# A change to a kernel

A Trainium2 kernel in raw Bass. Each change is traced through the code before it is run; then its result is given, and at the end why.

## The inputs

From the reference program:

~~~python
kernel_name = 'mk_vit_tower_cls_d4_tok_img768_r4_d547cc'
~~~

The reference program's inputs, by name, type and shape:

~~~text
x: float32 [8, 3, 128, 128]
cls_tok: float32 [1, 1, 192]
L0_tok_w_patch: float32 [768, 192]
L0_tok_b_patch: float32 [192]
L0_tok_g1: float32 [192]
L0_tok_beta1: float32 [192]
L0_tok_w_qkv: float32 [192, 2304]
L0_tok_w_out: float32 [768, 192]
L0_tok_b_out: float32 [192]
L0_tok_g2: float32 [192]
L0_tok_beta2: float32 [192]
L0_tok_w_ff1: float32 [192, 768]
L0_tok_b_ff1: float32 [768]
L0_tok_w_ff2: float32 [768, 192]
L0_tok_b_ff2: float32 [192]
L0_attn_Wq: float32 [192, 768]
L0_attn_Wk: float32 [192, 768]
L0_attn_Wv: float32 [192, 384]
L0_attn_Wg: float32 [192, 384]
L0_attn_Wo: float32 [384, 192]
L0_attn_gn_weight: float32 [384]
L0_attn_gn_bias: float32 [384]
L0_ffn_router_w: float32 [16, 192]
L0_ffn_w1: float32 [192, 3072]
L0_ffn_w2: float32 [3072, 192]
L1_attn_W_Q: float32 [12, 192, 64]
L1_attn_b_Q: float32 [12, 64]
L1_attn_W_K: float32 [12, 192, 64]
L1_attn_b_K: float32 [12, 64]
L1_attn_W_V: float32 [12, 192, 64]
L1_attn_b_V: float32 [12, 64]
L1_attn_W_O: float32 [12, 64, 192]
L1_attn_b_O: float32 [192]
L1_ffn_router_w: float32 [192, 8]
L1_ffn_w1: float32 [8, 192, 768]
L1_ffn_w2: float32 [8, 768, 192]
L2_attn_w_qkv: float32 [576, 192]
L2_attn_b_qkv: float32 [576]
L2_attn_w_proj: float32 [192, 192]
L2_attn_b_proj: float32 [192]
L2_ffn_fc1_w: float32 [768, 192]
L2_ffn_fc1_b: float32 [768]
L2_ffn_fc2_w: float32 [192, 768]
L2_ffn_fc2_b: float32 [192]
L2_ffn_gate_pair: float32 [6, 2, 192]
L2_ffn_atom_in_w: float32 [5, 768, 192]
L2_ffn_atom_in_b: float32 [5, 768]
L2_ffn_atom_out_w: float32 [5, 192, 768]
L2_ffn_atom_out_b: float32 [5, 192]
L2_ffn_balance_bias: float32 [6, 2]
L3_attn_w_q: float32 [8, 192, 96]
L3_attn_w_k: float32 [8, 192, 96]
L3_attn_w_v: float32 [8, 192, 96]
L3_attn_w_o: float32 [8, 96, 192]
L3_attn_rel_emb: float32 [8, 199, 96, 1]
L3_ffn_slots: float32 [64, 192]
L3_ffn_scale: float32 [64]
L3_ffn_fc1_weight: float32 [64, 192, 768]
L3_ffn_fc1_bias: float32 [64, 768]
L3_ffn_fc2_weight: float32 [64, 768, 192]
L3_ffn_fc2_bias: float32 [64, 192]
L3_ffn_norm_weight: float32 [192]
~~~

## The kernel

This version passes the check below. Parts that the changes do not touch are left out, as marked.

~~~python
from contextlib import ExitStack
import numpy as np
import concourse.bass as bass
from concourse import mybir
F32 = mybir.dt.float32
BF16 = mybir.dt.bfloat16
I32 = mybir.dt.int32
ALU = mybir.AluOpType
ACT = mybir.ActivationFunctionType
AX = mybir.AxisListType
B = 8
PATCHES = 64
T = PATCHES + 1
N = B * T
HALF = N // 2
D = 192
KC, KP = 2, 96
MLP = 768
HC = MLP // 128
SLOTS = 64
# ... lines 21 to 24 left out
ENTRY_TOK = 0
ENTRY_MOE0 = 1
ENTRY_MOE1 = ENTRY_MOE0 + 4
# ... lines 28 to 34 stand in the diff
    b_patch=2, cls=2, g1=2, beta1=2, g2=2, beta2=2, tok_b_out=2, tok_b_ff1=6, tok_b_ff2=2,
    gn_w=3, gn_b=3, router0=KC * E0, b_q=6, b_k=6, b_o=2, router1=KC * E1,
    b_qkv=9, b_proj=2, fc1_b=6, fc2_b=2, gate_pair=KC * 2 * NCLS, balance=2 * NCLS,
    atom_in_b=ATOMS * HC, atom_out_b=2 * KC * NCLS,
    norm_w=2, slots=D, slot_scale=1, slot_b1=SLOTS * HC, slot_b2=KC * SLOTS,
)
PACKS = dict(
    tok=dict(w_patch=6 * D, wq=KC * 768, wk=KC * 768, wv=KC * 768, wo=6 * D),
    ret=dict(wq=KC * 768, wk=KC * 768, wv=KC * 384, wg=KC * 384, wo=3 * D,
             cos_q=T, sin_q=T, cos_k=T, sin_k=T, mask=6 * T, perm=128),
    rope=dict(wq=KC * 768, wk=KC * 768, wv=KC * 768, wo=6 * D, b_v=768,
              cos=T, sin=T, causal=T, perm=128),
    quant=dict(w_qkv=9 * D, w_proj=KC * 384),
    rel=dict(wq=KC * 768, wk=KC * 768, wv=KC * 768, wo=8 * D, emb=12 * 96, flip=T),
)
def offsets(fields):
    at, out = 0, {}
# ... lines 52 to 55 left out
LAST = 99
class Signal:
    def __init__(self, sem):
        self.sem, self.base, self.total = sem, 0, 0
    def take(self, total):
        part = Signal(self.sem)
        part.base, part.total = self.base, total
        self.base += total
        return part
    def at(self, n):
        assert 1 <= n <= self.total, (n, self.total)
        return self.sem, self.base + n
class Order:
    def __init__(self, sem):
        self.sem, self.n = sem, 0
    def settle(self, eng, ins):
        self.n += 1
        ins.then_inc(self.sem, 1)
        eng.wait_ge(self.sem, self.n)
class Env:
# ... lines 76 to 81 stand in the diff
        ap = ap.unsqueeze(1)
    return ap.to_broadcast(list(shape))
def norm_stage(e, gamma=None, beta=None, center=True):
    h, xc, sq, xn, std = e.h, e.xc, e.sq, e.xn, e.std
    h_ready = e.h_ready
# ... lines 87 to 90 left out
    def tensor(pe):
        for r in h_ready:
# ... lines 93 to 120 left out
    def scalar(act):
        act.wait_ge(*xc_ready.at(1))
        act.activation(sq[:, :, :], xc[:, :, :], ACT.Square).then_inc(sq_ready.sem, 1)
        act.wait_ge(*var_ps.at(1))
        act.activation(halves(std[:, :]), e.ps[0:KP, 2:4, 0:HALF], ACT.Sqrt, bias=e.eps[0:KP, :],
                       scale=1.0 / D).then_inc(std_ready.sem, 1)
    e.add(tensor=tensor, vector=vector, scalar=scalar)
def project_stage(e, units, ready, pack=None):
# ... lines 129 to 135 left out
        for i, (rows, parts, _, _) in enumerate(units):
# ... lines 137 to 143 left out
    def scalar(act):
        for i in range(0, n, 2):
            rows, _, dst, bias = units[i]
            act.wait_ge(*ps_ready.at(i + 1))
            act.activation(halves(dst), e.ps[0:rows, 2 * (i % 4):2 * (i % 4) + 2, 0:HALF], ACT.Identity,
                           bias=0.0 if bias is None else bias).then_inc(by_act.sem, 1)
    def vector(dve):
        for i in range(1, n, 2):
            rows, _, dst, bias = units[i]
# ... lines 153 to 156 left out
            else:
                dve.tensor_scalar(halves(dst), src, bias, None, ALU.add).then_inc(by_dve.sem, 1)
    e.add(tensor=tensor, scalar=scalar, vector=vector)
def rotate_stage(e, units, perm, ready):
# ... lines 161 to 188 left out
    def scalar(act):
        for i in range(n):
# ... lines 191 to 194 left out
            bias = units[i][1]
            act.activation(halves(x[:, i % 2, :]), e.ps[:, 2 * (i % 2):2 * (i % 2) + 2, 0:HALF], ACT.Identity,
                           bias=0.0 if bias is None else bias).then_inc(x_sb.sem, 1)
# ... lines 198 to 218 left out
    e.add(tensor=tensor, scalar=scalar, gpsimd=gpsimd, vector=vector)
def attention_stage(e, kind, wv, ready, q_of, k_of, heads, dv, scale, t0=0, b_v=None, causal=None, bias=None,
# ... lines 221 to 251 left out
    def tensor(pe):
# ... lines 253 to 282 left out
        def outputs(b):
# ... lines 284 to 287 left out
            for i in range(hh):
                for par in range(2):
                    h = 2 * i + par
                    rows = slice(64 * par, 64 * par + 64) if paired else slice(0, dv)
# ... lines 292 to 302 left out
    def scalar(act):
        def values(b):
# ... lines 305 to 309 left out
            if b_v is None:
                act.activation(dst, src, ACT.Copy).then_inc(v_sb.sem, 1)
# ... lines 312 to 407 left out
    e.add(tensor=tensor, scalar=scalar, gpsimd=gpsimd, vector=vector)
def out_stage(e, parts, ready, bias=None):
# ... lines 410 to 427 left out
    e.add(tensor=tensor, vector=vector)
    e.h_ready = [added.at(1)]
def ffn_stage(e, first, entries, func, bias=None, out_bias=None, expert_of=None, ready=(), add=None):
    n = entries * HC
    up_ps, acted = e.sig["ffn_up"].take(n), e.sig["ffn_act"].take(n)
    gated = e.sig["ffn_gated"].take(n) if expert_of else None
    down, added = e.sig["ffn_down"].take(n), e.sig["h_ready"].take(1)
# ... lines 435 to 439 left out
    def tensor(pe):
# ... lines 441 to 443 left out
        def up(c):
            entry = first + c // HC
            if c % HC == 0:
                pe.wait_ge(e.up_loaded[entry % RING], 16 * (entry // RING + 1))
            if c >= 2:
                pe.wait_ge(*acted.at(c - 1))
            w = e.w_up[:, entry % RING, :].rearrange("p (k n) -> p k n", k=KC)
            for u in range(2):
                for k in range(KC):
                    last = pe.matmul(e.ps[:, 2 * (c % 2) + u, 0:HALF], w[:, k, 128 * (c % HC):128 * (c % HC) + 128],
                                     halves(e.xn[:, k, :])[:, u, :], start=(k == 0), stop=(k == KC - 1))
            last.then_inc(up_ps.sem, 1)
        def dn(c):
            entry = first + c // HC
            if c % HC == 0:
                pe.wait_ge(e.down_loaded[entry % RING], 16 * (entry // RING + 1))
            pe.wait_ge(*hidden_ready.at(c + 1))
            w = e.w_down[:, entry % RING, :].rearrange("p (c n) -> p c n", c=HC)
            for j in range(KC):
                for u in range(2):
                    last = pe.matmul(e.ps[0:KP, 4 + 2 * j + u, 0:HALF], w[:, c % HC, KP * j:KP * j + KP],
                                     halves(e.hid[:, c % 3, :])[:, u, :], start=(c == 0), stop=(c == n - 1))
            last.then_inc(down.sem, 1)
# ... lines 467 to 471 left out
    def scalar(act):
        for c in range(n):
            act.wait_ge(*up_ps.at(c + 1))
            if c >= 3:
                act.wait_ge(*down.at(c - 2))
            act.activation(halves(e.hid[:, c % 3, :]), e.ps[:, 2 * (c % 2):2 * (c % 2) + 2, 0:HALF], func,
                           bias=0.0 if bias is None else bias[:, c:c + 1]).then_inc(acted.sem, 1)
    def vector(dve):
        if expert_of:
            for c in range(n):
                dve.wait_ge(*acted.at(c + 1))
                dve.tensor_tensor(e.hid[:, c % 3, :], e.hid[:, c % 3, :], e.gates[:, expert_of(c), :], ALU.mult)\
                   .then_inc(gated.sem, 1)
        dve.wait_ge(*down.at(n))
# ... lines 486 to 494 left out
    e.add(tensor=tensor, scalar=scalar, vector=vector)
    e.h_ready = [added.at(1)]
# ... lines 497 to 548 left out
    e.add(tensor=tensor, scalar=scalar, vector=vector)
def build(nc, a, scratch, out):
    e = Env()
    e.scratch = scratch
    with ExitStack() as ctx:
        def sb(name, shape, dt=F32):
            return ctx.enter_context(nc.sbuf_tensor(name, shape, dt))
        def sem(name):
            return ctx.enter_context(nc.semaphore(name))
        res_at, res_n = offsets(RESIDENT)
        pack_at = {k: offsets(v) for k, v in PACKS.items()}
        res = sb("resident_sb", [128, res_n])
        pack_buf = [sb("pack_a", [128, max(pack_at[k][1] for k in ("tok", "rope", "rel"))]),
                    sb("pack_b", [128, max(pack_at[k][1] for k in ("ret", "quant"))])]
        def field(name, rows=128):
            at, n = res_at[name]
            return res[0:rows, at:at + n]
        def packed(stage, name, rows=128):
            at, n = pack_at[stage][0][name]
# ... lines 568 to 575 stand in the diff
        e.qT, e.kT, e.oT = big
        e.big = big
        work = sb("work", [128, 4680])
        e.work = work
        def part(at, rows, shape):
            n = 1
            for s in shape:
                n *= s
            names = " ".join(f"d{i}" for i in range(len(shape)))
            return work[0:rows, at:at + n].rearrange(f"p ({names}) -> p {names}",
                                                     **{f"d{i}": s for i, s in enumerate(shape)})
        e.part = part
        e.z = part(0, T, [2, 2, 390])
        e.pt = part(1560, T, [2, 2, 390])
        e.vb = part(3120, T, [2, 768])
# ... lines 591 to 595 left out
        e.mx, e.rs = sb("row_max", [T, 2, 6]), sb("row_sum", [T, 2, 2, 6])
        e.rt_p, e.rt_left = sb("rt_p", [T, B, E0]), sb("rt_left", [T, B, E0])
        e.rt_m8, e.rt_sum = sb("rt_m8", [T, B, 8]), sb("rt_sum", [T, B])
        e.eps = sb("eps", [128, 1])
        e.qs, e.qs2, e.qi = sb("q_scalars", [128, 64]), sb("q_scalars2", [128, 8]), sb("q_int", [128, 1], I32)[:, :]
        e.mx12, e.fi = sb("q_rows", [T, 2, 4, PADC]), sb("q_rows_int", [T, 4, PADC], I32)
        e.v16 = sb("q_values", [T, 768], BF16)
        e.emb_sum = sb("emb_sum", [86, 12])
        e.ps = ctx.enter_context(nc.psum_tensor("ps", [128, 8, 512], F32))
        names = """mean_ps xc_ready sq_ready var_ps std_ready xn_ready proj_ps proj_by_act proj_by_dve
            rot_ps rot_x rot_swapped rot_cosed rot_sined rot_turned
            att_v_ps att_v_sb att_s_ps att_s_read att_z att_p att_r att_pn att_pt_ps att_pt_sb att_o_ps att_o_sb
            att_fill out_ps h_ready ffn_up ffn_act ffn_gated ffn_down
            rt_ps rt_z rt_p rt_g rt_rep_ps rt_rep_sb""".split() + EXTRA_SIGNALS
        e.sig = {n: Signal(sem(n)) for n in names}
# ... lines 611 to 616 stand in the diff
        e.down_loaded = [sem(f"down_loaded{i}") for i in range(RING)]
        e.up_used, e.down_used = [], []
        progs = dict(tensor=[], vector=[], scalar=[], gpsimd=[], sync=[])
        def add(**k):
            for name, f in k.items():
                progs[name].append(f)
        e.add = add
        e.a = a
        e.nc = nc
        e.sem = sem
        e.sb = sb
        stages = ALL_STAGES[:LAST]
        def first_scalar(act):
            act.dma_start(pack_buf[1][:, 0:pack_at["ret"][1]], a["pack_ret"]).then_inc(e.pack_loaded[1], 16)
# ... lines 631 to 638 left out
        add(scalar=first_scalar, vector=first_vector, tensor=first_tensor, gpsimd=first_gpsimd)
        e.pack_uses = [1, 1]
        e.pack_buf, e.pack_at = pack_buf, pack_at
        e.h_ready = None
        for s in stages:
            s(e)
        h_ready = e.h_ready
        block = ctx.enter_context(nc.Block())
        @block.sync
        def _(sp):
# ... lines 649 to 655 stand in the diff
                if i >= RING:
                    sp.wait_ge(*e.down_used[i - RING])
                sp.dma_start(e.w_down[:, i % RING, :], a["ffn_down"][i]).then_inc(e.down_loaded[i % RING], 16)
            for f in progs["sync"]:
                f(sp)
            for r in h_ready:
                sp.wait_ge(*r)
            for slot in range(2):
                sp.wait_ge(e.pack_loaded[slot], 16 * e.pack_uses[slot])
            sp.dma_start(out, e.h[:, :, :]).then_inc(e.out_stored, 16)
            sp.wait_ge(e.out_stored, 16)
# ... lines 667 to 690 left out
    e.add(scalar=scalar)
def kc(ap, width):
    return lambda k, lo=0, hi=width: ap[:, k * width + lo:k * width + hi]
# ... lines 694 to 706 left out
    e.h_ready = e.projected
# ... lines 708 to 724 left out
    def add(dve, added):
        for j in range(KC):
            last = dve.scalar_tensor_tensor(
                out=halves(e.h[:, j, :]), in0=e.ps[0:KP, 4 + 2 * j:6 + 2 * j, 0:HALF],
                scalar=e.field("tok_b_ff2")[0:KP, j:j + 1], in1=halves(e.h[:, j, :]), op0=ALU.add, op1=ALU.add)
        e.dve_order.settle(dve, last)
        hv = e.h[:, :, :].rearrange("p k (b t) -> p k b t", t=T)
        dve.tensor_copy(hv[:, :, :, 0], e.field("cls", KP).unsqueeze(2).to_broadcast([KP, KC, B]))\
           .then_inc(added.sem, 1)
# ... lines 734 to 794 left out
    e.add(tensor=tensor, scalar=scalar, vector=vector)
# ... lines 796 to 829 left out
    ffn_stage(e, ENTRY_MOE1, E1, ACT.Gelu, expert_of=lambda c: c // HC, ready=[e.gated])
# ... lines 831 to 833 left out
def stage_quant(e):
# ... lines 835 to 838 left out
    at = [e.pack_at["quant"][1]]
    def ints(rows, n):
        lo = at[0]
# ... lines 842 to 858 left out
    s_att, negx0, x15, invx0, tmpi, half = col1(53), col1(54), col1(55), col1(56), col1(57), col1(58)
    pre, s_ctx, ratio_c = col1(59), col1(60), col1(61)
# ... lines 861 to 867 left out
    def w_vector(dve):
# ... lines 869 to 887 left out
        dve.tensor_copy(wpT, ps16(3)[:, 0:PADC * D]).then_inc(wT_sb.sem, 1)
# ... lines 889 to 906 left out
    e.add(vector=w_vector, tensor=w_tensor)
    norm_stage(e)
    x_ready = e.xn_ready
    def peak_gpsimd(i):
        def gpsimd(pool):
            pool.wait_ge(*peak.at(i))
            pool.partition_all_reduce(red, mx1, 128, bass.bass_isa.ReduceOp.max).then_inc(peaked.sem, 1)
        return gpsimd
    def x_vector(dve):
# ... lines 916 to 923 left out
        round16(dve, x_int.rearrange("p (k n) -> p k n", k=KC), e.xc[:, :, :]).then_inc(xint_ready.sem, 1)
# ... lines 925 to 928 left out
        dve.tensor_copy(half, s_x).then_inc(bint_ready.sem, 1)
    bint_ready = e.sig["q_bint"].take(1)
    e.add(vector=x_vector, gpsimd=peak_gpsimd(1))
# ... lines 932 to 961 left out
    e.add(vector=r_vector, gpsimd=peak_gpsimd(2))
# ... lines 963 to 1013 left out
    def scalar(act):
        act.wait_ge(*q16_ready.at(1))
        for b in range(B):
# ... lines 1017 to 1022 left out
            act.activation(r_, r_, ACT.Identity, bias=negx0[0:T, :], scale=0.5).then_inc(sg["v"].sem, 1)
# ... lines 1024 to 1079 left out
    e.add(tensor=tensor, scalar=scalar, gpsimd=gpsimd, vector=vector)
    c16_ready = e.sig["q_c16"].take(1)
    def c_vector(dve):
# ... lines 1083 to 1097 left out
        for j in range(KC):
            last = dve.tensor_scalar(halves(e.xc[:, j, :]), e.ps[0:KP, 2 * j:2 * j + 2, 0:HALF],
                                     bint_p[:, j:j + 1], out_s[:, j:j + 1], ALU.add, ALU.mult)
        dve_do(dve, last)
        dve.tensor_tensor(e.h[:, :, :], e.h[:, :, :], e.xc[:, :, :], ALU.add).then_inc(added.sem, 1)
    out_ps, added = e.sig["out_ps"].take(1), e.sig["h_ready"].take(1)
    def c_tensor(pe):
# ... lines 1105 to 1107 left out
                for c in range(PADC):
                    last = pe.matmul(e.ps[0:KP, 2 * j + u, 0:HALF], wpT[:, KP * (KC * c + j):KP * (KC * c + j) + KP],
                                     ctx16[:, c, u * HALF:(u + 1) * HALF], start=(c == 0), stop=(c == PADC - 1))
# ... lines 1111 to 1116 stand in the diff
    R = 2
    do = lambda dve, ins: e.dve_order.settle(dve, ins)
    cl = e.part(1600, KP, [KC, NCLS, B])
    prod = e.part(1700, KP, [KC, R, NCLS, B])
    c2 = e.part(1900, KP, [KC, NC_TOK])
    gw = e.field("gate_pair", KP).rearrange("p (k r n) -> p k r n", k=KC, r=R)
    gw2 = e.part(2000, KP, [KC, R * NCLS])
    lens = e.part(2030, 128, [NC_TOK + R * NCLS])
    lg = e.part(2100, 128, [R, NCLS, B])
    m = e.part(2200, 128, [NCLS, B])
    gate = e.part(2300, 128, [R, NCLS, B])
    H = [e.part(2400 + 288 * r, 128, [HC, NCLS, B]) for r in range(R)]
    pre = [e.part(3000 + 288 * i, 128, [HC, NCLS, B]) for i in range(2)]
    res = [e.part(3600 + 96 * r, KP, [KC, NCLS, B]) for r in range(R)]
# ... lines 1131 to 1136 left out
        for src, lo, n in ((prod.rearrange("p k r n b -> p k (r n b)"), 0, 96), (c2, 96, 48), (gw2, 144, 12)):
# ... lines 1138 to 1174 left out
    e.add(tensor=g_tensor, scalar=g_scalar, vector=g_vector)
# ... lines 1176 to 1184 left out
    up, pre_ready, acted = e.sig["a_up"].take(ATOMS), e.sig["a_pre"].take(ATOMS), e.sig["a_act"].take(ATOMS)
    down, added = e.sig["a_down"].take(ATOMS), e.sig["h_ready"].take(1)
# ... lines 1187 to 1190 left out
    def tensor(pe):
        for a in range(ATOMS):
            entry = ENTRY_ATOM + a
            pe.wait_ge(e.up_loaded[entry % RING], 16 * (entry // RING + 1))
# ... lines 1195 to 1201 left out
            last.then_inc(up.sem, 1)
        pe.wait_ge(*acted.at(ATOMS))
        for a in range(ATOMS):
            entry = ENTRY_ATOM + a
            pe.wait_ge(e.down_loaded[entry % RING], 16 * (entry // RING + 1))
# ... lines 1207 to 1213 left out
            last.then_inc(down.sem, 1)
    def scalar(act):
        for a in range(ATOMS):
            act.wait_ge(*pre_ready.at(a + 1))
            route = 0 if a < 3 else 1
            act.activation(H[route][:, :, classes(a), :], pre[a % 2][:, :, classes(a), :], ACT.Gelu)\
               .then_inc(acted.sem, 1)
    def vector(dve):
        bias = e.field("atom_in_b").rearrange("p (a c) -> p a c", a=ATOMS)
        for a in range(ATOMS):
            dve.wait_ge(*up.at(a + 1))
            if a >= 2:
                dve.wait_ge(*acted.at(a - 1))
# ... lines 1227 to 1230 left out
        dve.wait_ge(*down.at(ATOMS))
# ... lines 1232 to 1239 left out
    e.add(tensor=tensor, scalar=scalar, vector=vector)
    e.h_ready = [added.at(1)]
def stage_rel_attn(e):
# ... lines 1243 to 1246 left out
    bias = e.zf[0:T, :, 0:4 * T]
# ... lines 1248 to 1258 left out
    def b_scalar(act):
# ... lines 1260 to 1264 left out
        act.dma_start(hankel, bass.AP(e.scratch.tensor, 0, [[1, T], [W, 8], [1, T]])).then_inc(e.hankel_loaded, 16)
# ... lines 1266 to 1272 left out
    e.add(vector=b_vector, scalar=b_scalar, tensor=b_tensor)
# ... lines 1274 to 1278 left out
    attention_stage(e, "biased", lambda k, g: wv(k, 384 * g, 384 * g + 384), e.projected,
                    attn_qk(e.qT, 96), attn_qk(e.kT, 96), 8, 96, 96 ** -0.5, bias=bias)
    wo = e.packed("rel", "wo", 96).rearrange("p (h n) -> p h n", h=8)
    out_stage(e, [((lambda j, c=c: wo[:, c, KP * j:KP * j + KP]), (lambda u, c=c: halves(e.oT[0:96, c, :])[:, u, :]))
                  for c in range(8)], [e.attended])
def stage_slots(e):
    norm_stage(e)
# ... lines 1286 to 1292 stand in the diff
    dispT = e.big[1][0:T, 2, 0:S * B].rearrange("p (b s) -> p b s", b=B)
    combT = e.big[1][0:S, 3, :].rearrange("p (b t) -> p b t", b=B)
    xrow = e.big[1][0:T, 4:7, :].rearrange("p c n -> p (c n)")[:, 0:B * D]
    yrow = e.big[2][0:S, 0:3, :].rearrange("p c n -> p (c n)")[:, 0:B * D]
# ... lines 1297 to 1303 stand in the diff
    def ones_sum(pe, src, bank):
        for u in range(2):
            for k in range(KC):
# ... lines 1307 to 1309 left out
    def tensor(pe):
        pe.wait_ge(*s["slr"].at(1))
        for k in range(KC):
            last = pe.transpose(e.ps[0:KP, 7, k * S:k * S + S], sl[:, k * KP:(k + 1) * KP], e.ident[0:S, 0:S])
# ... lines 1314 to 1319 left out
        for b in range(B):
            for k in range(KC):
                last = pe.transpose(e.ps[0:T, 4 + b // 2, (b % 2) * D + k * KP:(b % 2) * D + k * KP + KP],
                                    xr[:, k, b * T:b * T + T], e.ident[0:KP, 0:KP])
        pe.wait_ge(*s["tok"].at(1))
        for u in range(2):
            for k in range(KC):
                pe.matmul(e.ps[0:S, u, 0:HALF], slT[:, k, :], halves(tok[:, k, :])[:, u, :],
                          start=(k == 0), stop=(k == KC - 1))
        for b in range(B):
            for k in range(KC):
                last = pe.matmul(e.ps[0:T, 2, b * S:b * S + S], tok[:, k, b * T:b * T + T], slT[:, k, :],
# ... lines 1332 to 1334 left out
        for b in range(B):
            pe.transpose(e.ps[0:T, 3, b * S:b * S + S], disp[:, b, :], e.ident[0:S, 0:S])
        for b in range(B):
# ... lines 1338 to 1346 stand in the diff
        act.wait_ge(*s["sl2"].at(1))
        act.activation(sn[:, 1:2], sn[:, 0:1], ACT.Sqrt).then_inc(s["sln"].sem, 1)
        act.wait_ge(*x_ready)
        act.activation(e.sq[:, :, :], e.xn[:, :, :], ACT.Square).then_inc(s["ms_sq"].sem, 1)
        act.wait_ge(*s["ms_ps"].at(1))
        act.activation(halves(e.std[:, :]), e.ps[0:KP, 0:2, 0:HALF], ACT.Sqrt, bias=e.eps[0:KP, :], scale=1.0 / D)\
# ... lines 1353 to 1360 left out
    def vector(dve):
# ... lines 1362 to 1382 left out
        dve.tensor_tensor(tok, xr, e.std[:, :].unsqueeze(1).to_broadcast([KP, KC, N]), ALU.mult).then_inc(s["tok"].sem, 1)
# ... lines 1384 to 1389 left out
        dve.tensor_tensor(disp.rearrange("p (u b) t -> p u b t", u=2), lgd,
                          md.rearrange("p (u b) -> p u b", u=2).unsqueeze(3).to_broadcast([S, 2, B // 2, T]),
                          ALU.subtract)
        dve.tensor_tensor(comb, lgc, mc.unsqueeze(2).to_broadcast([T, B, S]), ALU.subtract).then_inc(s["z"].sem, 1)
        dve.tensor_copy(xrow.rearrange("p (q n) -> p q n", q=4), e.ps[0:T, 4:8, 0:2 * D])
# ... lines 1395 to 1399 left out
        dve.tensor_tensor(disp, disp, sd.unsqueeze(2).to_broadcast([S, B, T]), ALU.mult)
        dve.tensor_tensor(comb, comb, sc.unsqueeze(2).to_broadcast([T, B, S]), ALU.mult).then_inc(s["w"].sem, 1)
        dve.wait_ge(*s["t_ps"].at(1))
# ... lines 1403 to 1508 stand in the diff
                                    y2[:, k, :, b], e.ident[0:KP, 0:KP])
        last.then_inc(turned.sem, 1)
        pe.wait_ge(*rows_sb.at(1))
        for j in range(KC):
            for b in range(B):
                last = pe.matmul(e.ps[0:KP, 4 + 2 * j + b // 4, (b % 4) * T:(b % 4) * T + T],
                                 yrow[:, b * D + j * KP:b * D + j * KP + KP], combT[:, b, :], start=True, stop=True)
        last.then_inc(out_ps.sem, 1)
    def o_vector(dve):
        dve.wait_ge(*turned.at(1))
        dve.tensor_copy(yrow.rearrange("p (q n) -> p q n", q=4), e.ps[0:S, 0:4, 0:2 * D]).then_inc(rows_sb.sem, 1)
        dve.wait_ge(*out_ps.at(1))
        for j in range(KC):
            last = dve.tensor_tensor(halves(e.h[:, j, :]), e.ps[0:KP, 4 + 2 * j:6 + 2 * j, 0:HALF],
                                     halves(e.h[:, j, :]), ALU.add)
# ... lines 1524 to 1537 stand in the diff
    at, n = offsets(fields)
    out = np.zeros((128, n), np.float32)
    for name, v in values.items():
        lo, width = at[name]
        v = v.reshape(v.shape[0], -1)
        assert v.shape[1] == width, (name, v.shape, width)
        out[0:v.shape[0], lo:lo + width] = v
    assert set(values) == set(fields), set(fields) ^ set(values)
    return out
def constant_tables():
    f = np.float32
    pos = np.arange(T, dtype=f)
    half = 64
    inv = f(1.0) / f(10000.0) ** (np.arange(half, dtype=f) / f(half))
# ... lines 1552 to 1574 left out
def host_layout(i):
    i = {k: np.asarray(v) for k, v in i.items()}
    c = constant_tables()
    def rows(w, p=KP):
# ... lines 1579 to 1593 left out
    a["resident"] = pack_fields(RESIDENT, dict(
        ones=np.ones((128, 128)), ident=np.eye(128), group_ones=c["group_ones"],
        b_patch=col(i["L0_tok_b_patch"], KP), cls=col(i["cls_tok"].reshape(-1), KP),
# ... lines 1597 to 1600 left out
        router0=rows(i["L0_ffn_router_w"].T), b_q=col(i["L1_attn_b_Q"][:, rope].reshape(-1), 128),
        b_k=col(i["L1_attn_b_K"][:, rope].reshape(-1), 128), b_o=col(i["L1_attn_b_O"], KP),
        router1=rows(i["L1_ffn_router_w"]), b_qkv=col(padded_b.reshape(-1), 128),
        b_proj=col(i["L2_attn_b_proj"], KP), fc1_b=col(i["L2_ffn_fc1_b"], 128), fc2_b=col(i["L2_ffn_fc2_b"], KP),
        gate_pair=i["L2_ffn_gate_pair"].reshape(NCLS, 2, KC, KP).transpose(3, 2, 1, 0),
        balance=np.broadcast_to(i["L2_ffn_balance_bias"].T.reshape(1, 2 * NCLS), (128, 2 * NCLS)),
# ... lines 1607 to 1613 stand in the diff
        w_patch=rows(i["L0_tok_w_patch"], 128), wq=rows(wqkv[:, 0:768]), wk=rows(wqkv[:, 768:1536]),
        wv=rows(wqkv[:, 1536:]), wo=rows(i["L0_tok_w_out"], 128)))
    a["pack_ret"] = pack_fields(PACKS["ret"], dict(
        wq=rows(i["L0_attn_Wq"]), wk=rows(i["L0_attn_Wk"]), wv=rows(i["L0_attn_Wv"]), wg=rows(i["L0_attn_Wg"]),
        wo=rows(i["L0_attn_Wo"], 128), cos_q=c["cos_q"], sin_q=c["sin_q"], cos_k=c["cos_k"], sin_k=c["sin_k"],
        mask=c["mask"], perm=c["swap64"]))
    a["pack_rope"] = pack_fields(PACKS["rope"], dict(
        wq=rows(heads(i["L1_attn_W_Q"][:, :, rope])), wk=rows(heads(i["L1_attn_W_K"][:, :, rope])),
        wv=rows(heads(i["L1_attn_W_V"])), wo=rows(i["L1_attn_W_O"].reshape(768, D), 128),
        b_v=np.broadcast_to(i["L1_attn_b_V"].reshape(1, 768), (T, 768)), cos=c["cos"], sin=c["sin"],
        causal=c["causal"], perm=c["swap32"]))
    a["pack_quant"] = pack_fields(PACKS["quant"], dict(
        w_qkv=rows(padded.reshape(9 * 128, D), 128), w_proj=rows(padded_p.reshape(D, 384))))
    a["pack_rel"] = pack_fields(PACKS["rel"], dict(
        wq=rows(heads(i["L3_attn_w_q"])), wk=rows(heads(i["L3_attn_w_k"])), wv=rows(heads(i["L3_attn_w_v"])),
        wo=i["L3_attn_w_o"].transpose(1, 0, 2), emb=emb, flip=np.eye(T)[::-1]))
    x = i["x"].reshape(B, 3, 8, 16, 8, 16).transpose(3, 5, 1, 0, 2, 4).reshape(768, B, PATCHES)
    full = np.zeros((768, B, T), np.float32)
# ... lines 1632 to 1642 stand in the diff
    from concourse.bass_utils import run_bass_kernel_spmd
    arrays = host_layout(inputs)
    nc = bacc.Bacc("TRN2", target_bir_lowering=False, num_devices=1)
# ... lines 1646 to 1651 left out
    return np.ascontiguousarray(got.transpose(2, 1, 0).reshape(B, T, D))
~~~

## The check

Each version is built for the chip and then run in the instruction-level simulator with its race detector on. The run must end, and the outputs must be finite and agree with the reference within bounds. A version can fail by a data race, a semaphore race, a deadlock, NaN or inf, wrong values, a read of memory that it has not written, or a refusal by the build. The simulator fills memory that was never written with NaN and refuses most reads of bytes that still belong to an earlier tile.

## Change 1, to the kernel above

~~~diff
--- before.py
+++ after.py
@@ -28,7 +28,8 @@
 ENTRY_FC = ENTRY_MOE1 + E1
 ENTRY_ATOM = ENTRY_FC + 1
 ENTRY_SLOT = ENTRY_ATOM + ATOMS
-ENTRIES = ENTRY_SLOT + SLOTS
+ENTRIES = ENTRY_SLOT
+UNIT = 3 * MLP
 RING = 4
 RESIDENT = dict(
     ones=128, ident=128, group_ones=128,
@@ -76,6 +77,8 @@
     pass
 def halves(ap):
     return ap.rearrange("p (u n) -> p u n", u=2)
+def strided(ap, offset, *dims):
+    return bass.AP(ap.tensor, ap.offset + offset, [list(ap.ap[0])] + [list(d) for d in dims])
 def over_images(table, shape):
     ap = table
     for _ in shape[1:-1]:
@@ -568,8 +571,12 @@
             return pack_buf[("tok", "ret", "rope", "quant", "rel").index(stage) % 2][0:rows, at:at + n]
         e.field, e.packed = field, packed
         e.ones, e.ident = field("ones"), field("ident")
-        e.w_up = sb("w_up", [KP, RING, KC * MLP])
+        w_up = sb("w_up", [128, RING, KC * MLP])
+        e.w_up = w_up[0:KP, :, :]
         e.w_down = sb("w_down", [128, RING, HC * D])
+        flat = [w_up[:, :, :].rearrange("p r n -> p (r n)"), e.w_down[:, :, :].rearrange("p r n -> p (r n)"),
+                pack_buf[1], pack_buf[0]]
+        e.slot_places = [f[:, UNIT * p:UNIT * p + UNIT] for f in flat for p in range(2)]
         e.h, e.xn, e.xc, e.sq = (sb(n, [KP, KC, N]) for n in ("h", "xn", "xc", "sq"))
         e.std = sb("std", [KP, N])
         big = [sb(n, [128, 8, N]) for n in ("q_or_gates", "k_or_gates", "o_or_patches")]
@@ -611,6 +618,7 @@
         e.dve_order, e.act_order, e.pool_order = Order(sem("dve_order")), Order(sem("act_order")), Order(sem("pool_order"))
         e.res_loaded, e.out_stored = sem("res_loaded"), sem("out_stored")
         e.x_loaded = sem("x_loaded")
+        e.slot_zeroed, e.slot_loaded = sem("slot_zeroed"), [sem(f"slot_loaded{n}") for n in range(8)]
         e.scratch_written, e.hankel_loaded = sem("scratch_written"), sem("hankel_loaded")
         e.pack_loaded = [sem("pack_a_loaded"), sem("pack_b_loaded")]
         e.up_loaded = [sem(f"up_loaded{i}") for i in range(RING)]
@@ -649,7 +657,7 @@
             sp.dma_start(res[:, :], a["resident"]).then_inc(e.res_loaded, 16)
             sp.dma_start(e.oT[:, 0:6, :], a["patches"]).then_inc(e.x_loaded, 16)
             sp.dma_start(pack_buf[0][:, 0:pack_at["tok"][1]], a["pack_tok"]).then_inc(e.pack_loaded[0], 16)
-            for i in range(min(len(e.up_used) + (RING if SLOT_STAGES else 0), ENTRIES)):
+            for i in range(len(e.up_used)):
                 if i >= RING:
                     sp.wait_ge(*e.up_used[i - RING])
                 sp.dma_start(e.w_up[:, i % RING, :], a["ffn_up"][i]).then_inc(e.up_loaded[i % RING], 16)
@@ -1111,6 +1119,7 @@
         last.then_inc(out_ps.sem, 1)
     e.add(vector=c_vector, gpsimd=peak_gpsimd(3), tensor=c_tensor)
     e.h_ready = [added.at(1)]
+    e.pack_b_free = e.h_ready
 def stage_routes(e):
     norm_stage(e)
     x_ready = e.xn_ready
@@ -1286,7 +1295,7 @@
     do = lambda dve, ins: e.dve_order.settle(dve, ins)
     S = SLOTS
     xr, tok = e.big[0][0:KP, 0:2, :], e.big[0][0:KP, 2:4, :]
-    yT = e.big[0][0:KP, 4:6, 0:S * B].rearrange("p k (s b) -> p k s b", b=B)
+    ytop, ybot = e.big[0][:, 4, 0:S * B], e.big[0][:, 5, 0:S * B // 2]
     y2 = e.big[0][0:KP, 6:8, 0:S * B].rearrange("p k (s b) -> p k s b", b=B)
     disp = e.big[1][0:S, 0, :].rearrange("p (b t) -> p b t", b=B)
     comb = e.big[1][0:T, 1, 0:S * B].rearrange("p (b s) -> p b s", b=B)
@@ -1297,7 +1306,6 @@
     sl, sl2, slT = e.part(0, S, [D]), e.part(192, S, [D]), e.part(384, KP, [KC, S])
     sn = e.part(520, S, [2])
     mb, sb_ = e.part(530, T, [2, B]), e.part(550, T, [2, B])
-    hb, hg = e.part(600, 128, [2, HC, B]), e.part(700, 128, [2, HC, B])
     names = "sl2 sln slr slt_ps slt_sb ms_sq ms_ps ms_std xr l_sq l_ps l_n tok lg_ps z p w t_ps t_sb y_ps y_sb".split()
     s = {n: e.sig["so_" + n].take(1) for n in names}
     x_ready = e.xn_ready
@@ -1338,9 +1346,9 @@
             last = pe.transpose(e.ps[0:S, b // 4, (b % 4) * T:(b % 4) * T + T], comb[:, b, :], e.ident[0:T, 0:T])
         last.then_inc(s["t_ps"].sem, 1)
         pe.wait_ge(*s["t_sb"].at(1))
-        for k in range(KC):
+        for lo, m in ((0, 128), (128, 64)):
             for b in range(B):
-                last = pe.matmul(e.ps[0:KP, 4 + k, b * S:b * S + S], xrow[:, b * D + k * KP:b * D + k * KP + KP],
+                last = pe.matmul(e.ps[0:m, 4 + lo // 128, b * S:b * S + S], xrow[:, b * D + lo:b * D + lo + m],
                                  dispT[:, b, :], start=True, stop=True)
         last.then_inc(s["y_ps"].sem, 1)
     def scalar(act):
@@ -1403,106 +1411,174 @@
         dve.tensor_copy(combT.rearrange("p (u b) t -> p u b t", u=2), e.ps[0:S, 0:2, 0:HALF].rearrange("p u (b t) -> p u b t", t=T))
         dve.tensor_copy(dispT, e.ps[0:T, 3, 0:S * B].rearrange("p (b s) -> p b s", b=B)).then_inc(s["t_sb"].sem, 1)
         dve.wait_ge(*s["y_ps"].at(1))
-        for k in range(KC):
-            last = dve.tensor_copy(yT[:, k], e.ps[0:KP, 4 + k, 0:S * B].rearrange("p (b s) -> p s b", b=B))
+        dve.tensor_copy(ytop.rearrange("p (s b) -> p s b", b=B), e.ps[:, 4, 0:S * B].rearrange("p (b s) -> p s b", b=B))
+        for half in range(2):
+            last = dve.tensor_copy(ybot[64 * half:64 * half + 64].rearrange("p (s b) -> p s b", b=B),
+                                   e.ps[0:64, 5, 0:S * B].rearrange("p (b s o) -> p o s b", b=B, o=2)[:, half])
         last.then_inc(s["y_sb"].sem, 1)
     e.add(tensor=tensor, scalar=scalar, vector=vector)
-    up, pre, acted = e.sig["sl_up"], e.sig["sl_pre"], e.sig["sl_act"]
-    down, out = e.sig["sl_down"], e.sig["sl_out"]
-    place = lambda u: (ENTRY_SLOT + u) % RING
-    loads = lambda u: (ENTRY_SLOT + u) // RING
-    GROUPS = SLOTS // RING
-    b1 = e.field("slot_b1").rearrange("p (s c) -> p s c", c=HC)
+    GS = 4
+    GR = GS * B
+    GROUPS = S // GS
+    sig = {n: e.sig["sl_" + n] for n in "stat up h turn1 pre act down y turn2 out".split()}
+    place = e.slot_places
+    b1 = e.field("slot_b1").rearrange("p (c s) -> p c s", c=HC)
     b2 = e.field("slot_b2", KP).rearrange("p (k s) -> p k s", k=KC)
-    def grouped(eng, body, last_body=None):
-        body(0)
-        with eng.Fori(1, GROUPS - 1) as i:
-            body(i)
-        (last_body or body)(GROUPS - 1)
-    def looped(i):
-        return not isinstance(i, int)
+    stat = e.part(600, 128, [2, 6, GR])
+    gel = e.part(1000, 128, [2, GS, HC, GR])
+    preb = e.part(2600, 128, [2, HC * GR])
+    hrow = e.part(3000, GR, [2, MLP])
+    yo = e.xc[0:GR, 0, 0:2 * D].rearrange("p (t n) -> p t n", t=2)
+    freed = list(e.h_ready)
+    def turns(eng, body):
+        body(0, False)
+        with eng.Fori(1, GROUPS // 2 - 1) as i:
+            body(i, False)
+        body(GROUPS // 2 - 1, True)
+    def since(eng, signal, n):
+        if not isinstance(n, int) or n > 0:
+            eng.wait_ge(signal.sem, n)
+    def slot_gpsimd(pool):
+        pool.memset(stat, 0.0)
+        pool.memset(gel, 0.0).then_inc(e.slot_zeroed, 1)
+        pool.wait_ge(e.slot_zeroed, 1)
+        pool.wait_ge(*s["y_sb"].at(1))
+        def body(i, final):
+            for v in range(2):
+                g = 2 * i + v
+                since(pool, sig["up"], 2 * g - 2)
+                f = stat[:, v].rearrange("p m r -> p (m r)")
+                pool.tensor_copy(strided(f, 0, [40, GS], [1, B]), ytop[:, bass.ds(g * GR, GR)].rearrange("p (u b) -> p u b", b=B))
+                for half in range(2):
+                    rows = slice(64 * half, 64 * half + 64)
+                    last = pool.tensor_copy(strided(f[rows], GS * GR + half * B, [48, 2], [1, B]),
+                                            ybot[rows, bass.ds(g * 2 * B, 2 * B)].rearrange("p (u b) -> p u b", b=B))
+                last.then_inc(sig["stat"].sem, 1)
+        turns(pool, body)
     def slot_tensor(pe):
-        pe.wait_ge(*s["y_sb"].at(1))
-        def do_up(i, u):
-            if looped(i) or RING * i + u >= 2:
-                pe.wait_ge(pre.sem, RING * i + u - 1)
-            p = place(u)
-            pe.wait_ge(e.up_loaded[p], 16 * (i + loads(u) + 1))
-            w = e.w_up[:, p, :].rearrange("p (k n) -> p k n", k=KC)
-            y = e.big[0][0:KP, 4:6, bass.ds((RING * i + u) * B, B)]
+        def up(i, v, p):
+            g = 2 * i + v
+            if p == 0:
+                pe.wait_ge(sig["stat"].sem, g + 1)
+                since(pe, sig["h"], g - 1)
+            pe.wait_ge(e.slot_loaded[4 * v + p], 16 * (i + 1))
+            w = place[4 * v + p].rearrange("p (m n) -> p m n", m=3)
+            for m, part in enumerate((2 * p, 2 * p + 1, GS + p)):
+                for n in range(2):
+                    last = pe.matmul(e.ps[0:GR, 2 * v + n, 0:384], stat[:, v, part, :], w[:, m, 384 * n:384 * n + 384],
+                                     start=(p == 0 and m == 0), stop=(p == 1 and m == 2))
+            last.then_inc(sig["up"].sem, 1)
+        def turn1(i, v):
+            g = 2 * i + v
+            pe.wait_ge(sig["h"].sem, g + 1)
+            since(pe, sig["pre"], g)
             for c in range(HC):
-                for k in range(KC):
-                    last = pe.matmul(e.ps[:, u % 2, B * c:B * c + B], w[:, k, 128 * c:128 * c + 128], y[:, k, :],
-                                     start=(k == 0), stop=(k == KC - 1))
-            last.then_inc(up.sem, 1)
-        def do_down(i, u):
-            p = place(u)
-            pe.wait_ge(e.down_loaded[p], 16 * (i + loads(u) + 1))
-            pe.wait_ge(acted.sem, RING * i + u + 1)
-            if looped(i) or RING * i + u >= 2:
-                pe.wait_ge(out.sem, RING * i + u - 1)
-            w = e.w_down[:, p, :].rearrange("p (c n) -> p c n", c=HC)
-            for j in range(KC):
-                for c in range(HC):
-                    last = pe.matmul(e.ps[0:KP, 2 + u % 2, B * j:B * j + B], w[:, c, KP * j:KP * j + KP],
-                                     hg[:, u % 2, c, :], start=(c == 0), stop=(c == HC - 1))
-            last.then_inc(down.sem, 1)
-        def body(i, final=False):
-            for u in range(RING):
-                if u + 1 < RING:
-                    do_up(i, u + 1)
-                elif not final:
-                    do_up(i + 1, 0)
-                do_down(i, u)
-        do_up(0, 0)
-        grouped(pe, body, lambda i: body(i, True))
+                last = pe.matmul(e.ps[:, 4, GR * c:GR * c + GR], hrow[:, v, 128 * c:128 * c + 128],
+                                 e.ident[0:GR, 0:GR], start=True, stop=True)
+            last.then_inc(sig["turn1"].sem, 1)
+        def dn(i, v):
+            g = 2 * i + v
+            pe.wait_ge(sig["act"].sem, g + 1)
+            since(pe, sig["y"], g - 1)
+            for p in range(2):
+                pe.wait_ge(e.slot_loaded[4 * v + 2 + p], 16 * (i + 1))
+                w = place[4 * v + 2 + p].rearrange("p (u c n) -> p u c n", u=2, c=HC)
+                for u in range(2):
+                    for c in range(HC):
+                        last = pe.matmul(e.ps[0:GR, 5 + v, 0:D], gel[:, v, 2 * p + u, c, :], w[:, u, c, :],
+                                         start=(p == 0 and u == 0 and c == 0), stop=(p == 1 and u == 1 and c == HC - 1))
+                last.then_inc(sig["down"].sem, 1)
+        def turn2(i, v):
+            g = 2 * i + v
+            pe.wait_ge(sig["y"].sem, g + 1)
+            since(pe, sig["out"], g)
+            for k in range(KC):
+                last = pe.matmul(e.ps[0:KP, 7, GR * k:GR * k + GR], yo[:, v, KP * k:KP * k + KP],
+                                 e.ident[0:GR, 0:GR], start=True, stop=True)
+            last.then_inc(sig["turn2"].sem, 1)
+        def body(i, final):
+            for v in range(2):
+                nxt = (i, 1) if v == 0 else (i + 1, 0)
+                more = v == 0 or not final
+                if more:
+                    up(*nxt, 0)
+                turn1(i, v)
+                if v == 1:
+                    turn2(i, 0)
+                elif not isinstance(i, int) or i != 0:
+                    turn2(i - 1, 1)
+                if more:
+                    up(*nxt, 1)
+                dn(i, v)
+        up(0, 0, 0)
+        up(0, 0, 1)
+        turns(pe, body)
+        turn2(GROUPS // 2 - 1, 1)
     def slot_scalar(act):
-        def body(i):
-            for u in range(RING):
-                act.wait_ge(pre.sem, RING * i + u + 1)
-                if looped(i) or RING * i + u >= 2:
-                    act.wait_ge(down.sem, RING * i + u - 1)
-                act.activation(hg[:, u % 2], hb[:, u % 2], ACT.Gelu).then_inc(acted.sem, 1)
-        grouped(act, body)
+        def body(i, final):
+            for v in range(2):
+                g = 2 * i + v
+                act.wait_ge(sig["up"].sem, 2 * g + 2)
+                since(act, sig["turn1"], g - 1)
+                act.activation(hrow[:, v].rearrange("p (n m) -> p n m", n=2), e.ps[0:GR, 2 * v:2 * v + 2, 0:384],
+                               ACT.Copy).then_inc(sig["h"].sem, 1)
+                act.wait_ge(sig["pre"].sem, g + 1)
+                since(act, sig["down"], 2 * g - 2)
+                out = strided(gel[:, v].rearrange("p u c r -> p (u c r)"), 0, [GR, HC], [HC * GR + B, GS], [1, B])
+                act.activation(out, preb[:, v].rearrange("p (c u b) -> p c u b", c=HC, u=GS), ACT.Gelu)\
+                   .then_inc(sig["act"].sem, 1)
+        act.wait_ge(e.slot_zeroed, 1)
+        turns(act, body)
     def slot_vector(dve):
-        def do_pre(i, u):
-            dve.wait_ge(up.sem, RING * i + u + 1)
-            if looped(i) or RING * i + u >= 2:
-                dve.wait_ge(acted.sem, RING * i + u - 1)
-            bias = b1[:, bass.ds(RING * i + u, 1), :].rearrange("p s c -> p (s c)").unsqueeze(2)
-            dve.tensor_tensor(hb[:, u % 2], e.ps[:, u % 2, 0:HC * B].rearrange("p (c b) -> p c b", b=B),
-                              bias.to_broadcast([128, HC, B]), ALU.add).then_inc(pre.sem, 1)
-        def do_out(i, u):
-            dve.wait_ge(down.sem, RING * i + u + 1)
-            bias = b2[:, :, bass.ds(RING * i + u, 1)]
-            dve.tensor_tensor(e.big[0][0:KP, 6:8, bass.ds((RING * i + u) * B, B)],
-                              e.ps[0:KP, 2 + u % 2, 0:KC * B].rearrange("p (k b) -> p k b", b=B),
-                              bias.to_broadcast([KP, KC, B]), ALU.add).then_inc(out.sem, 1)
-        def body(i, final=False):
-            for u in range(RING):
-                if u + 1 < RING:
-                    do_pre(i, u + 1)
-                elif not final:
-                    do_pre(i + 1, 0)
-                do_out(i, u)
-        do_pre(0, 0)
-        grouped(dve, body, lambda i: body(i, True))
+        def out(i, v):
+            g = 2 * i + v
+            dve.wait_ge(sig["turn2"].sem, g + 1)
+            bias = b2[:, :, bass.ds(g * GS, GS)].unsqueeze(3).to_broadcast([KP, KC, GS, B])
+            dve.tensor_tensor(e.big[0][0:KP, 6:8, bass.ds(g * GR, GR)].rearrange("p k (u b) -> p k u b", b=B),
+                              e.ps[0:KP, 7, 0:KC * GR].rearrange("p (k u b) -> p k u b", k=KC, b=B), bias, ALU.add)\
+               .then_inc(sig["out"].sem, 1)
+        def body(i, final):
+            for v in range(2):
+                g = 2 * i + v
+                dve.wait_ge(sig["turn1"].sem, g + 1)
+                since(dve, sig["act"], g - 1)
+                bias = b1[:, :, bass.ds(g * GS, GS)].unsqueeze(3).to_broadcast([128, HC, GS, B])
+                dve.tensor_tensor(preb[:, v].rearrange("p (c u b) -> p c u b", c=HC, u=GS),
+                                  e.ps[:, 4, 0:HC * GR].rearrange("p (c u b) -> p c u b", c=HC, u=GS), bias, ALU.add)\
+                   .then_inc(sig["pre"].sem, 1)
+                if v == 1:
+                    out(i, 0)
+                elif not isinstance(i, int) or i != 0:
+                    out(i - 1, 1)
+                dve.wait_ge(sig["down"].sem, 2 * g + 2)
+                since(dve, sig["turn2"], g - 1)
+                dve.tensor_copy(yo[:, v, :], e.ps[0:GR, 5 + v, 0:D]).then_inc(sig["y"].sem, 1)
+        turns(dve, body)
+        out(GROUPS // 2 - 1, 1)
     def slot_sync(sp):
-        def body(i):
-            for u in range(RING):
-                p = place(u)
-                sp.wait_ge(up.sem, RING * i + u + 1)
-                sp.dma_start(e.w_up[:, p, :], e.a["ffn_up"][ENTRY_SLOT + RING * (i + 1) + u]).then_inc(e.up_loaded[p], 16)
-                sp.wait_ge(down.sem, RING * i + u + 1)
-                sp.dma_start(e.w_down[:, p, :], e.a["ffn_down"][ENTRY_SLOT + RING * (i + 1) + u])\
-                  .then_inc(e.down_loaded[p], 16)
-        with sp.Fori(0, GROUPS - 1) as i:
-            body(i)
-    e.add(tensor=slot_tensor, scalar=slot_scalar, vector=slot_vector, sync=slot_sync)
+        for n in range(2 * GS):
+            if n == 0:
+                sp.wait_ge(*e.up_used[-1])
+            if n == 2:
+                sp.wait_ge(*e.down_used[-1])
+            if n == 4:
+                for r in e.pack_b_free:
+                    sp.wait_ge(*r)
+            if n == 6:
+                for r in freed:
+                    sp.wait_ge(*r)
+            sp.dma_start(place[n], e.a["slot_w"][n]).then_inc(e.slot_loaded[n], 16)
+        with sp.Fori(0, GROUPS // 2 - 1) as i:
+            for v in range(2):
+                for p in range(4):
+                    n = 4 * v + p
+                    sp.wait_ge(sig["up" if p < 2 else "down"].sem, 2 * (2 * i + v) + p % 2 + 1)
+                    sp.dma_start(place[n], e.a["slot_w"][8 * (i + 1) + n]).then_inc(e.slot_loaded[n], 16)
+    e.add(gpsimd=slot_gpsimd, tensor=slot_tensor, scalar=slot_scalar, vector=slot_vector, sync=slot_sync)
     turned, rows_sb = e.sig["so_yr_ps"].take(1), e.sig["so_yr_sb"].take(1)
     out_ps, added = e.sig["out_ps"].take(1), e.sig["h_ready"].take(1)
     def o_tensor(pe):
-        pe.wait_ge(out.sem, SLOTS)
+        pe.wait_ge(e.sig["sl_out"].sem, GROUPS)
         for b in range(B):
             for k in range(KC):
                 last = pe.transpose(e.ps[0:S, b // 2, (b % 2) * D + k * KP:(b % 2) * D + k * KP + KP],
@@ -1524,14 +1600,13 @@
         last.then_inc(added.sem, 1)
     e.add(tensor=o_tensor, vector=o_vector)
     e.h_ready = [added.at(1)]
-SLOT_STAGES = LAST >= 11
 EXTRA_SIGNALS = """gn_sums gn_ps gn_sq gn_silu gn_cent gn_std gn_done
     q_wint q_wt_ps q_wt_sb q_peak q_peaked q_xint q_bint q_q16 q_c16
     q_s_ps q_x q_f2 q_q q_pw q_r q_v q_e16 q_eT_ps q_eT_sb q_v_ps q_v_sb q_o_ps q_o_sb
     g_sq g_dots g_lens g_z g_p a_up a_pre a_act a_down rb_sum rb_flip rb_sb
     so_sl2 so_sln so_slr so_slt_ps so_slt_sb so_ms_sq so_ms_ps so_ms_std so_xr so_l_sq so_l_ps so_l_n so_tok
     so_lg_ps so_z so_p so_w so_t_ps so_t_sb so_y_ps so_y_sb so_yr_ps so_yr_sb
-    sl_up sl_pre sl_act sl_down sl_out""".split()
+    sl_stat sl_up sl_h sl_turn1 sl_pre sl_act sl_down sl_y sl_turn2 sl_out""".split()
 ALL_STAGES = [stage_embed, stage_tok_attn, stage_tok_ffn, stage_retention, stage_moe0, stage_rope_attn, stage_moe1,
               stage_quant, stage_routes, stage_rel_attn, stage_slots]
 def pack_fields(fields, values):
@@ -1607,7 +1682,7 @@
         atom_in_b=i["L2_ffn_atom_in_b"].reshape(ATOMS, HC, 128).transpose(2, 0, 1),
         atom_out_b=i["L2_ffn_atom_out_b"][dst].reshape(NCLS, 2, KC, KP).transpose(3, 1, 2, 0),
         norm_w=col(i["L3_ffn_norm_weight"], KP), slots=i["L3_ffn_slots"], slot_scale=i["L3_ffn_scale"][:, None],
-        slot_b1=i["L3_ffn_fc1_bias"].reshape(SLOTS, HC, 128).transpose(2, 0, 1),
+        slot_b1=i["L3_ffn_fc1_bias"].reshape(SLOTS, HC, 128).transpose(2, 1, 0),
         slot_b2=i["L3_ffn_fc2_bias"].reshape(SLOTS, KC, KP).transpose(2, 1, 0)))
     wqkv = i["L0_tok_w_qkv"]
     a["pack_tok"] = pack_fields(PACKS["tok"], dict(
@@ -1632,11 +1707,17 @@
     full[:, :, 1:] = x
     a["patches"] = np.ascontiguousarray(rows(full.reshape(768, N), 128))
     ups = [i["L0_tok_w_ff1"]] + [i["L0_ffn_w1"][:, 768 * n:768 * n + 768] for n in range(4)] + list(i["L1_ffn_w1"]) + \
-        [i["L2_ffn_fc1_w"].T] + [w.T for w in i["L2_ffn_atom_in_w"]] + list(i["L3_ffn_fc1_weight"])
+        [i["L2_ffn_fc1_w"].T] + [w.T for w in i["L2_ffn_atom_in_w"]]
     downs = [i["L0_tok_w_ff2"]] + [i["L0_ffn_w2"][768 * n:768 * n + 768] for n in range(4)] + list(i["L1_ffn_w2"]) + \
-        [i["L2_ffn_fc2_w"].T] + [w.T for w in i["L2_ffn_atom_out_w"]] + list(i["L3_ffn_fc2_weight"])
+        [i["L2_ffn_fc2_w"].T] + [w.T for w in i["L2_ffn_atom_out_w"]]
     a["ffn_up"] = np.stack([rows(w).reshape(KP, KC * MLP) for w in ups])
     a["ffn_down"] = np.stack([rows(w, 128).reshape(128, HC * D) for w in downs])
+    w1 = i["L3_ffn_fc1_weight"].reshape(SLOTS // 2, 2, D, MLP)
+    top = w1[:, :, 0:128].transpose(0, 2, 1, 3).reshape(SLOTS // 2, 128, 2 * MLP)
+    up = np.concatenate([top, w1[:, :, 128:].reshape(SLOTS // 2, 128, MLP)], axis=2)
+    down = i["L3_ffn_fc2_weight"].reshape(SLOTS // 2, 2, HC, 128, D).transpose(0, 3, 1, 2, 4)
+    a["slot_w"] = np.stack([up.reshape(-1, 2, 128, UNIT), down.reshape(-1, 2, 128, UNIT)], axis=1)\
+        .reshape(-1, 128, UNIT)
     return {k: np.ascontiguousarray(v) for k, v in a.items()}
 def kernel(**inputs):
     import concourse.bacc as bacc
~~~

### Trace

1. The hunks in order.
- Constants: `ENTRIES` stops before the slots, and `UNIT` = 3*768 = 2304.
- `strided` builds a hand-made AP.
- `w_up` grows to 128 rows. `slot_places` cuts two 2304-column places each from w_up, w_down, pack_b and pack_a.
- New semaphores: `slot_zeroed` and eight `slot_loaded`.
- The sync preload runs over `len(e.up_used)` only.
- stage_quant sets `pack_b_free`.
- stage_slots: y becomes `ytop`/`ybot` in big[0] planes 4 and 5; the matmuls use banks 4 and 5 with 128 and 64 rows.
- The per-slot loop becomes 16 groups of 4 slots over Pool, PE, ACT, DVE and SP. It uses work columns 600 to 4536, `xc`, and banks 0 to 7.
- Signal names, the `slot_b1` layout and host array `slot_w` change.

2. Place sizes. pack "ret" is 3072+1536+576+260+390+128 = 5962 and "tok" is 6912, so both buffers hold 4608. w_up has 4*1536 = 6144 columns; w_down has 4*6*192 = 4608, exactly two units. Only w_up's partition count grows. The slices fit.

3. Host layout. `up` is [32, 128, 2304]: top of slot 2p, top of slot 2p+1, then both 64-row bottoms stacked. `down` is [32, 128, 2*6*192]. The stack gives entries 4g and 4g+1 for up, 4g+2 and 4g+3 for down. Place n of pass i+1 loads `8 * (i + 1) + n`; with n = 4v+p that is group 2(i+1)+v. It agrees with PE's `place[4 * v + p]`.

4. Does `ybot` hold what stacked weights need? PSUM bank 5 has column b*64+s; `(b s o) -> p o s b` with o=2 splits odd and even slots, and half 0 lands on rows 0–63, half 1 on rows 64–127. Each half is 32*8 = 256 columns, the size of ybot. The matmul takes xrow columns b*192+128 for 64 rows. The layout is consistent.

5. stat. Slot u's top goes to offset 40u, i.e. part u, columns 8u to 8u+7. Bottoms go to 128 + 8*half + 48*pair: part 4 at column 0 or 8, part 5 at 16 or 24. PE reads parts 2p, 2p+1 and 4+p, so row 8u+b receives only slot u. ACT's Gelu output steps 32 over c, 200 over u and 1 over b, the matching diagonal of `gel`. The zeros elsewhere come from the memsets.

6. Accumulation and banks. Up group g opens on banks 2v and 2v+1 with `start=(p == 0 and m == 0)` and closes at p=1, m=2. Between them turn1 (bank 4) and turn2 (bank 7) run, so no other start clears those banks. dn uses 5+v. Before reuse, bank 4 waits on `pre` g, bank 7 on `out` g, banks 2v on `h` g-1, and bank 5+v on `y` g-1. The earlier users of banks 4 and 5 are closed by `y_sb`, which Pool awaits before `stat`, which PE awaits.

7. Semaphore run. First trip: up(0,0,0) waits stat 1 and slot_loaded[0] 16; up reaches 2; ACT makes h 1; turn1 makes turn1 1; DVE makes pre 1; ACT makes act 1; dn makes down 2; DVE makes y 1. In v=1, up(1,0,0) waits stat 3, h 1 and slot_loaded[0] 32; SP issues that load once up is 1. A middle trip i=3 waits 16*4 on its own places, and the next up waits 16*5. The last, i=7, omits the next up at v=1 and issues the final turn2 after. SP's loop 0 to 6 supplies passes 1 to 7. No cycle appears.

8. Weight reuse by SP. Places 0 and 1 wait `e.up_used[-1]`, 2 and 3 `e.down_used[-1]`, 4 and 5 the quant stage's h, 6 and 7 rel attention's h. The "rel" pack has index 4, hence pack_a, and its last use `wo` precedes that h. The reloads wait the matching up or down count. These waits close it.

9. Work columns: stat 600–984, gel 1000–2536, preb 2600–2984, hrow 3000–4536; the total is 4680. slots' own small parts end at 566. No overlap inside the stage. Who else uses these columns before? `e.z = part(0, T, [2, 2, 390])` covers 0–1560, `e.pt` 1560–3120 and `e.vb` 3120–4656, all used by rel attention just before, on rows 0 to 64.

10. Which wait precedes the first write into them? ACT and DVE write hrow and preb only after `up` and `turn1`, which descend from y_sb. Pool however begins with
`pool.memset(stat, 0.0)` and `pool.memset(gel, 0.0).then_inc(e.slot_zeroed, 1)`,
and `pool.wait_ge(*s["y_sb"].at(1))` stands after both. Nothing in slot_gpsimd comes before the memsets.

11. Could an earlier Pool wait cover it? stage_slots' norm_stage adds `tensor`, `vector`, `scalar` only, and so does the first slots program, while out_stage adds `tensor` and `vector` only; none puts a wait on Pool. The last Pool program before is attention_stage's `gpsimd=gpsimd`, whose body is left out. From the signal order att_pn, att_pt_ps, att_pt_sb, att_o_ps, the transposed probabilities leave PSUM into `e.pt` and PE then reads them. The PSUM page of the Trainium skill says GpSimd cannot access PSUM, so Pool cannot be the engine that fills pt from it; that write and PE's reads come after whatever Pool contributed to the final image, unless a hidden Pool line waits for them.

12. Consequence. Once Pool finishes its share, it can memset 600–2536 while image 7's z (second half 780–1560) is transposed and pt (1560–3120) is written by another engine and read by PE. The Trainium skill's overview says the engines are independent and unsynchronized access to the same memory is a real hazard. No printed semaphore joins those reads to the memset; slot_zeroed orders only what follows. This is an unordered write against reads and writes.

13. Remaining places. ACT's `act.wait_ge(e.slot_zeroed, 1)` guards gel before Gelu; PE reads gel after act. yo in xc: 384 of 520 columns on 32 rows, long after norm's use. The Pool operands are all SBUF. The broadcast biases have three free dimensions. These hold.

14. Ranking. The group loop traces clean; the opening memsets on Pool have no printed wait against rel attention's use of the same work columns. A data race is the expected first failure. The only remaining escape is a hidden Pool wait on the end of attention.

Verdict before the run: it fails with a data race (chance of passing: 14 in 100).

### Result

The version failed with a data race.

~~~text
RaceCondition: Single-core race (core 0)
WRITE(work) without proper synchronization with prior op WRITE(work) which is Pool instruction #84, but this WRITE is only synchronized with Pool instructions through #83.
Prior Instruction I-6926 :  PL TensorTensor wait:S[att_r]>=24 out=[dt.float32@work_set+780:[[4680, 65], [390, 2], [1, 260]]] in=[dt.float32@work_set+780:[[4680, 65], [390, 2], [1, 260]], dt.float32@row_sum_set+12:[[24, 65], [6, 2], [1, 4], [0, 65]]] op=AluOpType.mult  update:S[att_pn]++1
Current Instruction I-6927 :  PL Memset out=[dt.float32@work_set+600:[[4680, 128], [1, 384]]] mode=Const constant=0 
~~~

## Trying a fix

Step 10 names the fault: Pool's memset of `stat`, I-6927 at `work` column 600, precedes every slot-stage wait. The prior write, I-6926 at column 780, is Pool's own, synchronized only through #83. The `y_sb` wait must precede both memsets, covering `gel` too.

~~~diff
--- before.py
+++ after.py
@@ -1440,8 +1440,8 @@
             eng.wait_ge(signal.sem, n)
     def slot_gpsimd(pool):
+        pool.wait_ge(*s["y_sb"].at(1))
         pool.memset(stat, 0.0)
         pool.memset(gel, 0.0).then_inc(e.slot_zeroed, 1)
         pool.wait_ge(e.slot_zeroed, 1)
-        pool.wait_ge(*s["y_sb"].at(1))
         def body(i, final):
             for v in range(2):
~~~

`y_sb` comes after rel attention's result has passed through `out_stage`, the norm and the slot dispatch, so both memsets then follow the last uses of z and pt, I-6926 included. No cycle arises: nothing before `y_sb` needs `slot_zeroed` or `stat`, and ACT reaches its `slot_zeroed` wait after its earlier slot work. No space or count changes. The remaining risk is a second fault in the group loop or the weight reloads, which this race stopped short of. Chance of passing: 82 in 100.

The patched version failed with a data race.

~~~text
RaceCondition: Serialization hazard (Pool instruction with Q7 core 4 reading SBUF partitions 64-79 then Pool instruction with Q7 core 0 reading SBUF partitions 64-79): the earlier instruction is Pool instruction #87 and engine Pool is only synchronized with Pool instructions through #86 when the current instruction issues; two Q7 cores both reading, or both writing, the same 16 SBUF partitions at the same time can corrupt data and hang the Pool engine (seen on trn2 hardware). Make the Pool engine wait for the earlier instruction's completion before it issues the current one.
Earlier instruction:
I-6931 :  PL TensorCopy wait:S[slot_zeroed]>=1 out=[dt.float32@work_set+600:[[4680, 128], [40, 4], [1, 8]]] in=[dt.float32@q_or_gates_set+2080:[[4160, 128], [1, 32]]] 
Current instruction:
[cut]
~~~

### A second try, on top of the first

The memset race is gone; a fault that it hid shows. Pool instruction #87, I-6931, is the 128-partition copy of `ytop`, in which Q7 core 4 reads partitions 64-79. The current instruction's text is cut, but core 0 on 64-79 fits the `half` 1 copy: `rows` start at 64 and the cores count from there. No Pool wait separates the two. The same slip recurs between groups: the next `ytop` copy puts core 4 on partitions core 0 has just used, and the `up` wait reaches back only to group g-2. A repair needs completion waits at both places, with counts that follow the loop variable: a `slot_zeroed` increment on the `ytop` copy awaited at g+2, and the existing `stat` count awaited at g.

~~~diff
--- before.py
+++ after.py
@@ -1448,6 +1448,9 @@
                 g = 2 * i + v
                 since(pool, sig["up"], 2 * g - 2)
+                since(pool, sig["stat"], g)
                 f = stat[:, v].rearrange("p m r -> p (m r)")
-                pool.tensor_copy(strided(f, 0, [40, GS], [1, B]), ytop[:, bass.ds(g * GR, GR)].rearrange("p (u b) -> p u b", b=B))
+                pool.tensor_copy(strided(f, 0, [40, GS], [1, B]), ytop[:, bass.ds(g * GR, GR)].rearrange("p (u b) -> p u b", b=B))\
+                    .then_inc(e.slot_zeroed, 1)
+                pool.wait_ge(e.slot_zeroed, g + 2)
                 for half in range(2):
                     rows = slice(64 * half, 64 * half + 64)
~~~

The memset leaves `slot_zeroed` at 1 and group g's `ytop` copy raises it to g+2, so the `half` copies start after it; `stat` at g means the previous group's last copy has finished. Both counts come from Pool's earlier instructions, so no cycle arises. ACT's wait for 1 stays sound, since Pool awaits that increment before adding more. The loop body past this point has still not run, which leaves some risk of another hidden fault. Chance of passing: 80 in 100.

The patched version passed the check.

The last run confirms that both reported faults are gone; it tested the two waits of the second try only together, and neither was run on a chip. The patch cures, but `y_sb` is later than the end of rel attention that the memsets need, so their overlap with the norm and the dispatch is given up. In the first try, "synchronized only through #83" describes the current memset, not the prior write. That `y_sb` follows the last uses of z and pt rests partly on left-out lines; the second run, which got past both memsets, bears it out.

## Why change 1 failed

To the checker, issue order on Pool does not order two writes to the same bytes: the later one needs a wait that follows the earlier one's completion, or an explicit drain between them. The GPSIMD page of the Trainium skill says that consecutive Pool instructions are no barrier between its cores. The second fault rests on that and on counting cores from the operand's start partition. Before the change the slot stage had no Pool program, so neither order was needed.

On a chip: both Pool operands of the first pair appear to start at partition 0, so each core rewrites its own 16 partitions and this pair alone may be benign. The same missing wait lets the `gel` memset run against `pt` traffic of other engines, which the Trainium skill's overview calls a real hazard; harm is likely there, not run. The hazard of two cores on the same 16 partitions is real on trn2.

The trace in hindsight. Steps 10 and 12 decided the first fault. The reported pair is nearer than the one stressed: Pool's own `att_pn` write into z, not the later transpose of z or the `pt` traffic. Step 12 set it aside with "Once Pool finishes its share", taking issue order as completion. Step 11 guessed at left-out lines.

Steps 13 and 14 missed the second fault. Step 13 closed with "These hold" after "The Pool operands are all SBUF" as its only Pool test, and step 14 said "The group loop traces clean". Neither compared the start partitions of the three copies, 0, 0 and 64, though step 4 had named rows 64 to 127. What was missing were Pool's own waits between copies.

To carry over. When a stage adds a Pool program over shared work columns, check that its first write to each of them follows a wait that is ordered after the columns' last use, Pool's own earlier instruction included, and that a Pool wait for completion or an explicit drain stands between instructions that both read, or both write, shared partitions through operands that start at different partitions.
